# Query and key weights prepared at the end of phase A, operand loads split per block, and a regrouped output schedule in phase B

A Trainium2 kernel in Tile, reviewed for correctness before it was run.

## The reference

~~~python
import numpy as np
import jax
import jax.numpy as jnp
def _softmax(x, axis=-1):
    return jax.nn.softmax(x, axis=axis)
def _gelu(x):
    return jax.nn.gelu(x, approximate=True)
def _silu(x):
    return jax.nn.silu(x)
def _sigmoid(x):
    return jax.nn.sigmoid(x)
def _layernorm(x, axis=-1, eps=1e-5):
    m = jnp.mean(x, axis=axis, keepdims=True)
    v = jnp.var(x, axis=axis, keepdims=True)
    return (x - m) / jnp.sqrt(v + eps)
def _scatter_add(tgt, idx, src, axis=0):
    return tgt.at[idx].add(src)
def _segment_sum(src, seg, n):
    return jax.ops.segment_sum(src, seg, n)
kernel_name = 'mk_adj_resnorm_d2_adj_768_a76b01'
def setup_inputs(seed: int = 0):
    np.random.seed(seed)
    _w = jnp.asarray
    def _rec_inputs():
        import jax
        import jax.numpy as jnp
        _gk = jax.random.key(seed)
        x = -0.0005963 + 1.001 * jax.random.normal(jax.random.fold_in(_gk, 1), (128, 64, 768), jnp.float32)
        _w = (1.0 + jnp.arange(64, dtype=jnp.float32)) ** -0.5
        _w = _w / _w.mean()
        _pij = jnp.clip(0.125 * _w[:, None] * _w[None, :], 0.0, 1.0)
        _a = jax.random.uniform(jax.random.fold_in(_gk, 2), (128, 64, 64)) < _pij
        adj = _a
        return x, adj
    x, adj = _rec_inputs()
    def _L0_gnn_setup():
        import jax, jax.numpy as jnp
        import numpy as np
        ATT_HEAD = 12
        IN_DIM = 768
        OUT_DIM = IN_DIM // ATT_HEAD
        LEAKY_ALPHA = 0.2
        B, N = (8, 512)
        key = jax.random.key(seed)
        ks = jax.random.split(key, 8)
        feat_in = jax.random.normal(ks[0], (B, N, IN_DIM), dtype=jnp.float32)
        adj = jax.random.randint(ks[1], (B, N, N), 0, 2) > 0
        lim_W = float(np.sqrt(6.0 / (IN_DIM + OUT_DIM)))
        W = jax.random.uniform(ks[2], (ATT_HEAD, IN_DIM, OUT_DIM), minval=-lim_W, maxval=lim_W, dtype=jnp.float32)
        b = jnp.zeros((OUT_DIM,), dtype=jnp.float32)
        lim_w = float(np.sqrt(6.0 / (OUT_DIM + 1)))
        w_src = jax.random.uniform(ks[3], (ATT_HEAD, OUT_DIM, 1), minval=-lim_w, maxval=lim_w, dtype=jnp.float32)
        w_dst = jax.random.uniform(ks[4], (ATT_HEAD, OUT_DIM, 1), minval=-lim_w, maxval=lim_w, dtype=jnp.float32)
        std_H = float(np.sqrt(2.0 / (IN_DIM + IN_DIM)))
        H_w = jax.random.normal(ks[5], (IN_DIM, IN_DIM), dtype=jnp.float32) * std_H
        H_b = jax.random.normal(ks[6], (IN_DIM,), dtype=jnp.float32) * 0.01
        return {'feat_in': feat_in, 'adj': adj, 'W': W, 'b': b, 'w_src': w_src, 'w_dst': w_dst, 'H_w': H_w, 'H_b': H_b}
    _L0_gnn_all = _L0_gnn_setup()
    _L0_gnn_in = {k: v for k, v in _L0_gnn_all.items() if k in ('W', 'b', 'w_src', 'w_dst', 'H_w', 'H_b', )}
    del _L0_gnn_all
    def _L1_gnn_setup():
        import jax, jax.numpy as jnp
        import numpy as np
        B, S, H = (4, 2048, 768)
        NUM_HEADS = 6
        HEAD_SIZE = H // NUM_HEADS
        NEG = -9000000000000000.0
        def _heads(x):
            b, s, _ = x.shape
            return x.reshape(b, s, NUM_HEADS, HEAD_SIZE).transpose(0, 2, 1, 3)
        key = jax.random.key(seed)
        ks = jax.random.split(key, 10)
        seq_inputs = jax.random.normal(ks[0], (B, S, H), dtype=jnp.float32)
        gm = jax.random.randint(ks[1], (B, S, S), 0, 2) > 0
        graph_mask = gm | jnp.eye(S, dtype=bool)[None]
        sc = 1.0 / np.sqrt(H)
        Wq = jax.random.normal(ks[2], (H, H), dtype=jnp.float32) * sc
        bq = jnp.zeros((H,), dtype=jnp.float32)
        Wk = jax.random.normal(ks[3], (H, H), dtype=jnp.float32) * sc
        bk = jnp.zeros((H,), dtype=jnp.float32)
        Wv = jax.random.normal(ks[4], (H, H), dtype=jnp.float32) * sc
        bv = jnp.zeros((H,), dtype=jnp.float32)
        Wf = jax.random.normal(ks[5], (H, H), dtype=jnp.float32) * sc
        bf = jnp.zeros((H,), dtype=jnp.float32)
        return {'seq_inputs': seq_inputs, 'Wq': Wq, 'bq': bq, 'Wk': Wk, 'bk': bk, 'Wv': Wv, 'bv': bv, 'Wf': Wf, 'bf': bf, 'graph_mask': graph_mask}
    _L1_gnn_all = _L1_gnn_setup()
    _L1_gnn_in = {k: v for k, v in _L1_gnn_all.items() if k in ('Wq', 'bq', 'Wk', 'bk', 'Wv', 'bv', 'Wf', 'bf', )}
    del _L1_gnn_all
    return {
        "x": x,
        "adj": adj,
        "L0_gnn_W": _L0_gnn_in["W"],
        "L0_gnn_b": _L0_gnn_in["b"],
        "L0_gnn_w_src": _L0_gnn_in["w_src"],
        "L0_gnn_w_dst": _L0_gnn_in["w_dst"],
        "L0_gnn_H_w": _L0_gnn_in["H_w"],
        "L0_gnn_H_b": _L0_gnn_in["H_b"],
        "L1_gnn_Wq": _L1_gnn_in["Wq"],
        "L1_gnn_bq": _L1_gnn_in["bq"],
        "L1_gnn_Wk": _L1_gnn_in["Wk"],
        "L1_gnn_bk": _L1_gnn_in["bk"],
        "L1_gnn_Wv": _L1_gnn_in["Wv"],
        "L1_gnn_bv": _L1_gnn_in["bv"],
        "L1_gnn_Wf": _L1_gnn_in["Wf"],
        "L1_gnn_bf": _L1_gnn_in["bf"],
    }
def reference(x, adj, L0_gnn_W, L0_gnn_b, L0_gnn_w_src, L0_gnn_w_dst, L0_gnn_H_w, L0_gnn_H_b, L1_gnn_Wq, L1_gnn_bq, L1_gnn_Wk, L1_gnn_bk, L1_gnn_Wv, L1_gnn_bv, L1_gnn_Wf, L1_gnn_bf):
    import jax
    import jax.numpy as jnp
    def _L0_gnn_ref(feat_in, adj, W, b, w_src, w_dst, H_w, H_b):
        import jax, jax.numpy as jnp
        import numpy as np
        ATT_HEAD = 12
        IN_DIM = 768
        OUT_DIM = IN_DIM // ATT_HEAD
        LEAKY_ALPHA = 0.2
        B, N = (8, 512)
        h = jnp.einsum('bnd,ade->bane', feat_in, W)
        th = jnp.tanh(h)
        attn_src = jnp.einsum('bane,aeo->bano', th, w_src)
        attn_dst = jnp.einsum('bane,aeo->bano', th, w_dst)
        attn = attn_src + jnp.swapaxes(attn_dst, 2, 3)
        attn = jnp.where(attn >= 0, attn, LEAKY_ALPHA * attn)
        mask = ~adj[:, None, :, :]
        attn = jnp.where(mask, jnp.float32(-999.0), attn)
        attn = jax.nn.softmax(attn, axis=-1)
        feat_out = jnp.einsum('banm,bame->bane', attn, h) + b
        feat_out = jnp.swapaxes(feat_out, 1, 2).reshape(feat_in.shape[0], feat_in.shape[1], -1)
        feat_out = jax.nn.elu(feat_out)
        gate = jax.nn.sigmoid(feat_in @ H_w.T + H_b)
        return gate * feat_out + (1.0 - gate) * feat_in
    def _L1_gnn_ref(seq_inputs, Wq, bq, Wk, bk, Wv, bv, Wf, bf, graph_mask):
        import jax, jax.numpy as jnp
        import numpy as np
        B, S, H = (4, 2048, 768)
        NUM_HEADS = 6
        HEAD_SIZE = H // NUM_HEADS
        NEG = -9000000000000000.0
        def _heads(x):
            b, s, _ = x.shape
            return x.reshape(b, s, NUM_HEADS, HEAD_SIZE).transpose(0, 2, 1, 3)
        q = _heads(seq_inputs @ Wq + bq)
        k = _heads(seq_inputs @ Wk + bk)
        v = _heads(seq_inputs @ Wv + bv)
        scores = jnp.einsum('bhqd,bhkd->bhqk', q, k) / np.sqrt(HEAD_SIZE)
        bias = jnp.where(graph_mask, 0.0, NEG)[:, None]
        probs = jax.nn.softmax(scores + bias, axis=-1)
        ctx = jnp.einsum('bhqk,bhkd->bhqd', probs, v)
        ctx = ctx.transpose(0, 2, 1, 3).reshape(seq_inputs.shape[0], seq_inputs.shape[1], H)
        return ctx @ Wf + bf
    x = _layernorm(x + _L0_gnn_ref(x, adj, L0_gnn_W, L0_gnn_b, L0_gnn_w_src, L0_gnn_w_dst, L0_gnn_H_w, L0_gnn_H_b), axis=-1)
    x = _layernorm(x + _L1_gnn_ref(x, L1_gnn_Wq, L1_gnn_bq, L1_gnn_Wk, L1_gnn_bk, L1_gnn_Wv, L1_gnn_bv, L1_gnn_Wf, L1_gnn_bf, adj), axis=-1)
    return x
~~~

## The kernel before

This version passed the check below.

~~~python
import math
from contextlib import ExitStack
import concourse.bass as bass
import concourse.tile as tile
from concourse import mybir
from concourse._compat import with_exitstack
from concourse.masks import make_identity
F32 = mybir.dt.float32
U8 = mybir.dt.uint8
AF = mybir.ActivationFunctionType
ALU = mybir.AluOpType
AX = mybir.AxisListType
PSUM = bass.MemoryType.PSUM
DRAM = bass.MemoryType.DRAM
P = 128
N = 64
D = 768
KC = D // P
KH = KC // 2
HALF = D // 2
H0, E0 = 12, 64
H1, E1 = 6, 128
BANK = 512
EP = E0 + 2
LEAKY = 0.2
EPS = 1e-5
NEG = -float(2**60)
X11, X12, X21, X22, S1, S2, S3, S4 = range(8)
W11, W21, W22, T1, T2, T3, N4 = range(7)
TURNS = (
    ("P1", 0, X11, W11),
    ("P6", 1, S2, T2),
    ("P2", 0, X12, W21),
    ("P7", 1, S3, T3),
    ("P5", 2, S1, T1),
    ("P4", 1, X22, N4),
    ("P3", 2, S4, W22),
)
class Beat:
    def __init__(self):
        self.lines = []
        self.soon = []
        self.due = None
    def start(self, line, after=0):
        self.lines.append([after, line])
    def product(self, emit, then):
        emit()
        self.tick()
        self.due = then
    def tick(self):
        due, self.due = self.due, None
        soon, self.soon = self.soon, []
        if due:
            due()
        for work in soon:
            work()
        for line in list(self.lines):
            if line[0] > 0:
                line[0] -= 1
                continue
            wait = next(line[1], None)
            if wait is None:
                self.lines.remove(line)
            else:
                line[0] = wait - 1
    def until(self, there):
        while not there():
            self.tick()
    def drain(self):
        while self.due or self.soon or self.lines:
            self.tick()
@with_exitstack
def two_layers(
    ctx: ExitStack,
    tc: tile.TileContext,
    x: bass.AP,
    xT: bass.AP,
    adj: bass.AP,
    w0: bass.AP,
    b0: bass.AP,
    w_src: bass.AP,
    w_dst: bass.AP,
    h_w: bass.AP,
    h_b: bass.AP,
    wq: bass.AP,
    bq: bass.AP,
    wk: bass.AP,
    bk: bass.AP,
    wv: bass.AP,
    bv: bass.AP,
    wf: bass.AP,
    bf: bass.AP,
    out: bass.AP,
):
    nc = tc.nc
    n_tiles = x.shape[0] // P
    n_quads = n_tiles // 4
    n_pairs = n_tiles // 2
    beat = Beat()
    const = ctx.enter_context(tc.tile_pool(name="const", bufs=1))
    wpool = ctx.enter_context(tc.tile_pool(name="weights", bufs=3))
    dram = ctx.enter_context(tc.tile_pool(name="dram", bufs=1, space=DRAM))
    dense = ctx.enter_context(tc.tile_pool(name="dense", bufs=4, space=PSUM))
    tiny = ctx.enter_context(tc.tile_pool(name="tiny", bufs=3))
    def sb(pool, shape, tag, name, bufs=None, dtype=F32):
        return pool.tile(shape, dtype, tag=tag, name=name, bufs=bufs)
    ident = const.tile([P, P], F32, name="ident")
    make_identity(nc, ident)
    power = const.tile([P, 1], F32, name="power")
    nc.vector.memset(power, -0.5)
    three = const.tile([P, 1], F32, name="three")
    nc.vector.memset(three, 3.0)
    bv_sb = const.tile([P, KC], F32, name="bv_sb")
    bq_sb = const.tile([P, H1], F32, name="bq_sb")
    bk_sb = const.tile([P, H1], F32, name="bk_sb")
    def prepared(w, name, queue, engine):
        t = sb(wpool, [P, 7, KH, HALF], "w", name)
        blocks = w.rearrange("(k c p) (m n) -> k m p c n", k=2, p=P, m=2)
        for at, k, m in ((W11, 0, 0), (W21, 1, 0), (W22, 1, 1), (T3, 0, 1)):
            queue.dma_start(t[:, at], blocks[k, m])
        yield t
        engine.tensor_tensor(t[:, T1], t[:, T3], t[:, W11], ALU.subtract)
        yield
        engine.tensor_tensor(t[:, T2], t[:, W22], t[:, T1], ALU.subtract)
        yield
        engine.tensor_tensor(t[:, T3], t[:, W22], t[:, T3], ALU.subtract)
        engine.tensor_tensor(t[:, N4], t[:, W21], t[:, T2], ALU.subtract)
    def at_once(steps):
        t = next(steps)
        for _ in steps:
            pass
        return t
    def heads(ap, n):
        return ap.rearrange("p (h e) -> p h e", h=n)
    def over_heads(ap, n):
        return ap.unsqueeze(1).to_broadcast([P, n, ap.shape[1]])
    def per_head(ap, k):
        return ap.unsqueeze(2).to_broadcast([P, ap.shape[1], k])
    def row(w, name, pool):
        t = pool.tile([P, w.shape[0]], F32, name=name)
        nc.sync.dma_start(t, w.partition_broadcast(P))
        return t
    def sums_of_tokens(engine, s, b11, b12, b21, b22):
        engine.tensor_tensor(s[:, 0], b21, b22, ALU.add)
        engine.tensor_tensor(s[:, 1], s[:, 0], b11, ALU.subtract)
        yield 1
        engine.tensor_tensor(s[:, 2], b11, b21, ALU.subtract)
        engine.tensor_tensor(s[:, 3], b12, s[:, 1], ALU.subtract)
    def by_token(name, blocks, w, reads):
        sums = [sb(dense, [P, BANK], "dense", f"{name}{i}") for i in range(3)]
        begun = set()
        for what, to, xb, wb in TURNS:
            ps = sums[to][:, 0:HALF]
            def emit():
                for c in range(KH):
                    nc.tensor.matmul(
                        ps,
                        lhsT=blocks[xb][:, c, :],
                        rhs=w[:, wb, c, :],
                        start=(c == 0 and to not in begun),
                        stop=(c == KH - 1),
                        skip_group_check=True,
                    )
            read = reads[what]
            beat.product(emit, lambda read=read, ps=ps: read(ps))
            begun.add(to)
    def variance_to_scale(y, eps, name):
        stats = tiny.tile([P, 2, nc.vector.BN_STATS_DIM], F32, tag="stats", name=f"st_{name}")
        for i in range(2):
            nc.vector.bn_stats(stats[:, i, :], y[:, i * HALF : (i + 1) * HALF])
        mv = tiny.tile([P, nc.vector.BN_AGGR_DIM], F32, tag="mv", name=f"mv_{name}")
        nc.vector.bn_aggr(mv, stats.rearrange("p a b -> p (a b)"))
        rs = tiny.tile([P, 2], F32, tag="rs", name=f"rs_{name}")
        nc.vector.tensor_scalar(rs[:, 0:1], mv[:, 1:2], eps, None, ALU.add)
        nc.vector.tensor_scalar(rs[:, 1:2], mv[:, 0:1], -1.0, None, ALU.mult)
        yield rs
        nc.gpsimd.tensor_tensor(rs[:, 0:1], rs[:, 0:1], power, ALU.pow)
        nc.gpsimd.tensor_tensor(rs[:, 1:2], rs[:, 1:2], rs[:, 0:1], ALU.mult)
    x1_there = [dram.tile([P, D], F32, name=f"x1_there_{t}") for t in range(n_tiles)]
    v_there = [dram.tile([P, D], F32, name=f"v_there_{t}") for t in range(n_tiles)]
    ops_there = [dram.tile([P, 2, 7 * KH, P], F32, name=f"ops_there_{q}") for q in range(n_quads)]
    def phase_a(pa, ps_a, dst_pool):
        w0_sb = at_once(prepared(w0, "w0_sb", nc.scalar, nc.vector))
        def load_xT(p):
            t = sb(pa, [P, KC, 2, P], "xT", f"xT_{p}", 1)
            nc.sync.dma_start(t, xT[:, p])
            return [t[:, 0:KH, 0], t[:, KH:KC, 0], t[:, 0:KH, 1], t[:, KH:KC, 1]]
        def x_blocks(p):
            b = load_xT(p)
            s = sb(pa, [P, 4, KH, P], "sx", f"sx_{p}", 1)
            yield 3
            yield from sums_of_tokens(nc.gpsimd, s, *b)
            blocks[p] = b + [s[:, i] for i in range(4)]
        blocks = {}
        beat.start(x_blocks(0))
        w_dst_sb = row(w_dst, "w_dst_sb", pa)
        w_src_sb = row(w_src, "w_src_sb", pa)
        b0_sb = row(b0, "b0_sb", pa)
        h_b_sb = row(h_b, "h_b_sb", pa)
        h_w_sb = at_once(prepared(h_w, "h_w_sb", nc.scalar, nc.gpsimd))
        nc.sync.dma_start(bv_sb, bv.rearrange("(c p) -> p c", p=P))
        nc.sync.dma_start(bq_sb, bq.rearrange("(c p) -> p c", p=P))
        nc.sync.dma_start(bk_sb, bk.rearrange("(c p) -> p c", p=P))
        wv_sb = at_once(prepared(wv, "wv_sb", nc.scalar, nc.gpsimd))
        step_b = pa.tile([P, HALF], F32, name="step_b")
        nc.gpsimd.tensor_tensor(step_b, h_b_sb[:, 0:HALF], h_b_sb[:, HALF:D], ALU.subtract)
        def tmp(name):
            return sb(pa, [P, D], "tmp", name, 8)
        def part(name):
            return sb(pa, [P, HALF], "part", name, 8)
        def tiles_of(p):
            return 4 * (p // 2) + p % 2, 4 * (p // 2) + p % 2 + 2
        def hidden(p, A, B):
            for S in (A, B):
                t = S["t"]
                S["h"] = sb(pa, [P, H0, EP], "h", f"h_{t}", 3)
                S["th"] = tmp(f"th_{t}")
                nc.gpsimd.memset(S["h"][:, :, E0 : E0 + 1], 1.0)
            u = {}
            def h_of(S, m):
                return S["h"][:, 6 * m : 6 * m + 6, 0:E0]
            def th_of(S, m):
                return heads(S["th"][:, m * HALF : (m + 1) * HALF], 6)
            def half_done(S, m):
                beat.soon.append(lambda: nc.scalar.activation(th_of(S, m), h_of(S, m), AF.Tanh))
            def p1(ps):
                u[1] = part(f"h1_{p}")
                nc.scalar.copy(u[1], ps)
            def p6(ps):
                u[2] = part(f"h2_{p}")
                nc.vector.tensor_tensor(u[2], u[1], ps, ALU.add)
            def p2(ps):
                nc.scalar.copy(h_of(A, 0), heads(ps, 6))
                nc.scalar.activation(th_of(A, 0), heads(ps, 6), AF.Tanh)
            def p7(ps):
                u[3] = part(f"h3_{p}")
                nc.vector.tensor_tensor(u[3], u[1], ps, ALU.add)
            def p5(ps):
                nc.vector.tensor_tensor(h_of(B, 1), heads(u[3], 6), heads(ps, 6), ALU.add)
                half_done(B, 1)
            def p4(ps):
                nc.vector.tensor_tensor(h_of(B, 0), heads(u[1], 6), heads(ps, 6), ALU.add)
                half_done(B, 0)
                beat.start(attend(B), 1)
            def p3(ps):
                nc.vector.tensor_tensor(h_of(A, 1), heads(u[2], 6), heads(ps, 6), ALU.add)
                half_done(A, 1)
                beat.start(attend(A), 1)
            by_token(f"h_{p}_", blocks[p], w0_sb, dict(P1=p1, P2=p2, P3=p3, P4=p4, P5=p5, P6=p6, P7=p7))
        def gate(p, A, B):
            for S in (A, B):
                t = S["t"]
                S["g"] = sb(pa, [P, D], "gate", f"g_{t}", 2)
                S["x"] = sb(pa, [P, D], "x", f"x_{t}", 2)
                nc.sync.dma_start(S["x"], x[t * P : (t + 1) * P, :])
            u = {}
            def g_of(S, m):
                return S["g"][:, m * HALF : (m + 1) * HALF]
            def done(S):
                g = S["g"]
                def steps():
                    nc.scalar.activation(g, g, AF.Tanh, scale=0.5)
                    yield 1
                    S["xg"] = tmp(f"xg_{S['t']}")
                    nc.scalar.activation(S["xg"], g, AF.Identity, bias=three, scale=-1.0)
                    yield 1
                    nc.gpsimd.tensor_tensor(S["xg"], S["xg"], S["x"], ALU.mult)
                beat.start(steps(), 0)
            def p1(ps):
                u[1] = part(f"g1_{p}")
                nc.vector.tensor_tensor(u[1], h_b_sb[:, HALF:D], ps, ALU.add)
                def more():
                    u[4] = part(f"g4_{p}")
                    nc.gpsimd.tensor_tensor(u[4], u[1], step_b, ALU.add)
                beat.soon.append(more)
            def p6(ps):
                u[2] = part(f"g2_{p}")
                nc.vector.tensor_tensor(u[2], u[1], ps, ALU.add)
            def p2(ps):
                nc.vector.tensor_tensor(g_of(A, 0), h_b_sb[:, 0:HALF], ps, ALU.add)
            def p7(ps):
                u[3] = part(f"g3_{p}")
                nc.vector.tensor_tensor(u[3], u[1], ps, ALU.add)
            def p5(ps):
                nc.vector.tensor_tensor(g_of(B, 1), u[3], ps, ALU.add)
            def p4(ps):
                nc.vector.tensor_tensor(g_of(B, 0), u[4], ps, ALU.add)
                done(B)
            def p3(ps):
                nc.vector.tensor_tensor(g_of(A, 1), u[2], ps, ALU.add)
                done(A)
            by_token(f"g_{p}_", blocks[p], h_w_sb, dict(P1=p1, P2=p2, P3=p3, P4=p4, P5=p5, P6=p6, P7=p7))
        def value(p):
            A, B = tiles_of(p)
            u = {}
            def kept(t, m, name):
                r = part(name)
                to = v_there[t][:, m * HALF : (m + 1) * HALF]
                beat.soon.append(lambda: nc.sync.dma_start(to, r))
                return r
            def p1(ps):
                u[1] = part(f"v1_{p}")
                nc.scalar.copy(u[1], ps)
            def p6(ps):
                u[2] = part(f"v2_{p}")
                nc.vector.tensor_tensor(u[2], u[1], ps, ALU.add)
            def p2(ps):
                nc.scalar.copy(kept(A, 0, f"v11_{p}"), ps)
            def p7(ps):
                u[3] = part(f"v3_{p}")
                nc.vector.tensor_tensor(u[3], u[1], ps, ALU.add)
            def p5(ps):
                nc.vector.tensor_tensor(kept(B, 1, f"v22_{p}"), u[3], ps, ALU.add)
            def p4(ps):
                nc.vector.tensor_tensor(kept(B, 0, f"v21_{p}"), u[1], ps, ALU.add)
            def p3(ps):
                nc.vector.tensor_tensor(kept(A, 1, f"v12_{p}"), u[2], ps, ALU.add)
            by_token(f"v_{p}_", x1_blocks.pop(p), wv_sb, dict(P1=p1, P2=p2, P3=p3, P4=p4, P5=p5, P6=p6, P7=p7))
        def attend(S):
            t, h, th = S["t"], S["h"], S["th"]
            bc = tmp(f"bc_{t}")
            nc.gpsimd.tensor_tensor(bc, th, w_dst_sb, ALU.mult)
            yield 1
            dst = tiny.tile([P, H0], F32, tag="dst", name=f"dst_{t}")
            nc.vector.tensor_reduce(dst, heads(bc, H0), AX.X, ALU.add)
            yield 1
            there = sb(dst_pool, [P, H0], "dst", f"there_{t}", 4)
            nc.sync.dma_start(there, dst)
            for b in range(2):
                rows = slice(b * N, (b + 1) * N)
                nc.sync.dma_start(
                    bc[rows, :],
                    there[rows, :].rearrange("j h -> (j h)").partition_broadcast(N),
                )
            nc.gpsimd.tensor_tensor(th, th, w_src_sb, ALU.mult)
            yield 2
            src = tiny.tile([P, H0], F32, tag="src", name=f"src_{t}")
            nc.vector.tensor_reduce(src, heads(th, H0), AX.X, ALU.add)
            yield 1
            d = tmp(f"d_{t}")
            dh = heads(d, H0)
            nc.gpsimd.tensor_tensor(
                dh, bc.rearrange("p (j h) -> p h j", h=H0), over_heads(S["bias"], H0), ALU.add
            )
            yield 1
            m = tiny.tile([P, H0], F32, tag="m0", name=f"m0_{t}")
            nc.vector.tensor_reduce(m, dh, AX.X, ALU.max)
            nc.vector.tensor_tensor(m, m, src, ALU.add)
            nc.vector.scalar_tensor_tensor(m, m, LEAKY, m, ALU.mult, ALU.max)
            up = tiny.tile([P, H0], F32, tag="up", name=f"up_{t}")
            nc.vector.tensor_tensor(up, src, m, ALU.subtract)
            low = tiny.tile([P, H0], F32, tag="low", name=f"low_{t}")
            nc.vector.scalar_tensor_tensor(low, src, LEAKY, m, ALU.mult, ALU.subtract)
            nc.gpsimd.tensor_tensor(
                h[:, :, 0:E0], h[:, :, 0:E0], over_heads(b0_sb, H0), ALU.add
            )
            yield 1
            e = tmp(f"e_{t}")
            nc.vector.scalar_tensor_tensor(heads(e, H0), dh, LEAKY, per_head(low, N), ALU.mult, ALU.add)
            nc.vector.tensor_tensor(dh, dh, per_head(up, N), ALU.add)
            yield 1
            nc.scalar.activation(e, e, AF.Exp)
            nc.scalar.activation(d, d, AF.Exp)
            hx = sb(pa, [P, 6, EP], "hx", f"hx_{t}", 2)
            hp = h.rearrange("p (c r) e -> p r c e", r=2)
            nc.sync.dma_start(hx[0:N, :, 0 : E0 + 1], hp[N:P, 0, :, 0 : E0 + 1])
            nc.sync.dma_start(hx[N:P, :, 0 : E0 + 1], hp[0:N, 1, :, 0 : E0 + 1])
            yield 1
            nc.vector.tensor_tensor(d, d, e, ALU.max)
            yield 1
            sT_ps = sb(ps_a, [P, 2 * BANK], "turned", f"sT_ps_{t}", 1)
            for c in range(KC):
                nc.tensor.transpose(sT_ps[:, c * P : (c + 1) * P], d[:, c * P : (c + 1) * P], ident)
            yield 1
            sT = tmp(f"sT_{t}")
            nc.scalar.copy(sT, sT_ps[:, 0:D])
            yield 1
            f_ps = sb(ps_a, [P, 2 * BANK], "f", f"f_ps_{t}", 1)
            for hd in range(H0):
                r = hd % 2
                at = r * BANK + hd // 2 * EP
                for b in range(2):
                    rows = slice(r * N, (r + 1) * N)
                    nc.tensor.matmul(
                        f_ps[b * N : (b + 1) * N, at : at + E0 + 1],
                        lhsT=sT[rows, hd // 2 * P + b * N : hd // 2 * P + (b + 1) * N],
                        rhs=(h[rows, hd, 0 : E0 + 1] if r == b else hx[rows, hd // 2, 0 : E0 + 1]),
                        start=True,
                        stop=True,
                    )
                if hd == 5:
                    yield 1
            yield 1
            f_ps = f_ps.rearrange("p (r n) -> p r n", r=2)[:, :, 0 : 6 * EP]
            f_ps = f_ps.rearrange("p r (c e) -> p r c e", c=6)
            r = tiny.tile([P, 2, 6, 1], F32, tag="r0", name=f"r0_{t}")
            nc.vector.reciprocal(r, f_ps[:, :, :, E0 : E0 + 1])
            f = sb(pa, [P, D], "y", f"f_{t}", 3)
            nc.vector.tensor_tensor(
                f.rearrange("p (c r e) -> p r c e", r=2, c=6),
                f_ps[:, :, :, 0:E0],
                r.to_broadcast([P, 2, 6, E0]),
                ALU.mult,
            )
            e = tmp(f"elu_{t}")
            nc.vector.tensor_scalar(e, f, 0.0, None, ALU.min)
            yield 1
            nc.scalar.activation(e, e, AF.Exp)
            yield 1
            nc.vector.scalar_tensor_tensor(f, e, -1.0, f, ALU.add, ALU.max)
            nc.vector.scalar_tensor_tensor(f, S["g"], 1.0, f, ALU.add, ALU.mult)
            nc.vector.tensor_tensor(f, f, S["xg"], ALU.add)
            yield 1
            scale = variance_to_scale(f, 4.0 * EPS, f"0_{t}")
            rs = next(scale)
            yield 1
            next(scale, None)
            yield 1
            nc.scalar.activation(f, f, AF.Identity, bias=rs[:, 1:2], scale=rs[:, 0:1])
            yield 1
            nc.sync.dma_start(x1_there[t], f)
            x1T_ps = sb(ps_a, [P, 2 * BANK], "turned", f"x1T_ps_{t}", 1)
            for c in range(KC):
                nc.tensor.transpose(x1T_ps[:, c * P : (c + 1) * P], f[:, c * P : (c + 1) * P], ident)
            yield 1
            p, side = S["p"], S["side"]
            if p not in x1_all:
                x1_all[p] = sb(pa, [P, 8, KH, P], "x1b", f"x1b_{p}", 1)
            xo = x1_all[p]
            nc.scalar.copy(
                xo[:, 2 * side : 2 * side + 2].rearrange("p k c t -> p (k c t)"), x1T_ps[:, 0:D]
            )
            turned[p] = turned.get(p, 0) + 1
            if turned[p] == 2:
                yield 1
                yield from sums_of_tokens(nc.gpsimd, xo[:, S1 : S4 + 1], *[xo[:, i] for i in range(4)])
                x1_blocks[p] = [xo[:, i] for i in range(8)]
                yield 1
                there = ops_there[p // 2][:, p % 2]
                nc.sync.dma_start(there[:, 0 : 2 * KH], xo[:, 0:2].rearrange("p k c t -> p (k c) t"))
                nc.sync.dma_start(there[:, 2 * KH : 7 * KH], xo[:, 3:8].rearrange("p k c t -> p (k c) t"))
        x1_all, x1_blocks, turned = {}, {}, {}
        def masks(p, A, B):
            a8 = sb(pa, [P, 2, N], "a8", f"a8_{p}", 2, U8)
            q, i = p // 2, p % 2
            nc.sync.dma_start(a8, adj[:, q, i : i + 3 : 2, :])
            bias = sb(pa, [P, 2, N], "bias", f"bias_{p}", 2)
            nc.vector.tensor_scalar(bias, a8, 1.0, -NEG, ALU.subtract, ALU.mult)
            A["bias"], B["bias"] = bias[:, 0, :], bias[:, 1, :]
        beat.drain()
        for p in range(n_pairs):
            ta, tb = tiles_of(p)
            A = {"t": ta, "p": p, "side": 0}
            B = {"t": tb, "p": p, "side": 1}
            masks(p, A, B)
            beat.until(lambda: p in blocks)
            hidden(p, A, B)
            gate(p, A, B)
            blocks.pop(p)
            if p + 1 < n_pairs:
                beat.start(x_blocks(p + 1), 1)
            if p:
                beat.until(lambda: p - 1 in x1_blocks)
                value(p - 1)
        beat.until(lambda: n_pairs - 1 in x1_blocks)
        value(n_pairs - 1)
        beat.drain()
    with (
        tc.tile_pool(name="pa", bufs=1) as pa,
        tc.tile_pool(name="ps_a", bufs=1, space=PSUM) as ps_a,
        tc.tile_pool(name="dst_there", bufs=1, space=DRAM) as dst_pool,
        tc.manual_schedule(),
    ):
        phase_a(pa, ps_a, dst_pool)
    def phase_b(pb, ps_b):
        wq_sb = at_once(prepared(wq, "wq_sb", nc.scalar, nc.vector))
        wk_sb = at_once(prepared(wk, "wk_sb", nc.scalar, nc.gpsimd))
        wf_sb = at_once(prepared(wf, "wf_sb", nc.scalar, nc.gpsimd))
        bf_sb = row(bf, "bf_sb", pb)
        def last_bias():
            for m, parts in enumerate((((0, W11), (1, W21)), ((0, W11), (0, T1), (1, W22)))):
                ps = sb(dense, [P, BANK], "dense", f"bias_ps_{m}")[:, 0:HALF]
                steps = [(k * KH + c, wb, c) for k, wb in parts for c in range(KH)]
                for i, (at, wb, c) in enumerate(steps):
                    nc.tensor.matmul(
                        ps,
                        lhsT=bv_sb[:, at : at + 1].to_broadcast([P, P]),
                        rhs=wf_sb[:, wb, c, :],
                        start=(i == 0),
                        stop=(i == len(steps) - 1),
                    )
                to = bf_sb[:, m * HALF : (m + 1) * HALF]
                nc.vector.tensor_tensor(to, to, ps, ALU.add)
        def part(name):
            return sb(pb, [P, HALF], "part", name, 8)
        def load(q):
            Q = {"q": q}
            ops = sb(pb, [P, 7 * KH, 2, P], "ops", f"ops_{q}", 1)
            for i in range(2):
                nc.sync.dma_start(ops[:, :, i, :], ops_there[q][:, i])
            b = [ops[:, k * KH : (k + 1) * KH].rearrange("p c i t -> p c (i t)") for k in range(7)]
            Q["blocks"] = b[0:2] + [None] + b[2:7]
            a8 = sb(pb, [P, 4, N], "a8", f"a8b_{q}", 2, U8)
            nc.sync.dma_start(a8, adj[:, q])
            bias = sb(pb, [P, 4, N], "bias", f"biasb_{q}", 2)
            nc.vector.tensor_scalar(bias, a8, 1.0, -NEG, ALU.subtract, ALU.mult)
            Q["bias"] = bias
            Q["v"] = []
            for i in range(4):
                v = sb(pb, [P, 2, HALF], "v", f"v_{q}_{i}", 4)
                there = v_there[4 * q + i].rearrange("(b j) n -> j b n", b=2)
                for r in range(2):
                    nc.sync.dma_start(v[r * N : (r + 1) * N], there[:, :, r * HALF : (r + 1) * HALF])
                Q["v"].append(v)
            Q["c"] = [sb(pb, [P, 2, KH, 2, P], "cT", f"cT_{q}_{i}", 3) for i in range(2)]
            return Q
        def by_feature(name, blocks, w, f, b_sb, r):
            sums = [sb(dense, [P, BANK], "dense", f"{name}{i}") for i in range(3)]
            begun = set()
            lo, hi = b_sb[:, f : f + 1], b_sb[:, f + 3 : f + 4]
            T = 2 * P
            u = {}
            def more(i, ps):
                u[i] = part(f"{name}u{i}")[:, 0:T]
                nc.vector.tensor_tensor(u[i], u[1], ps, ALU.add)
            def p1(ps):
                u[1] = part(f"{name}u1")[:, 0:T]
                nc.scalar.copy(u[1], ps)
            def p2(ps):
                nc.scalar.activation(r[:, 0, 0:T], ps, AF.Identity, bias=lo)
            def p5(ps):
                nc.vector.scalar_tensor_tensor(r[:, 1, T : 2 * T], ps, hi, u[3], ALU.add, ALU.add)
            def p4(ps):
                nc.vector.scalar_tensor_tensor(r[:, 0, T : 2 * T], ps, lo, u[1], ALU.add, ALU.add)
            def p3(ps):
                nc.vector.scalar_tensor_tensor(r[:, 1, 0:T], ps, hi, u[2], ALU.add, ALU.add)
            reads = dict(P1=p1, P2=p2, P3=p3, P4=p4, P5=p5, P6=lambda ps: more(2, ps), P7=lambda ps: more(3, ps))
            for what, to, xb, wb in TURNS:
                ps = sums[to][:, 0:T]
                def emit():
                    for c in range(KH):
                        nc.tensor.matmul(
                            ps,
                            lhsT=w[:, wb, c, f * P : (f + 1) * P],
                            rhs=blocks[xb][:, c, :],
                            start=(c == 0 and to not in begun),
                            stop=(c == KH - 1),
                            skip_group_check=True,
                        )
                read = reads[what]
                beat.product(emit, lambda read=read, ps=ps: read(ps))
                begun.add(to)
        def slab(Q, f, qT, kT):
            q = Q["q"]
            s_ps = sb(ps_b, [P, 4, 2, N], "s", f"s_ps_{q}_{f}", 1)
            for r in range(2):
                for i in range(4):
                    for b in range(2):
                        at = slice(i * P + b * N, i * P + (b + 1) * N)
                        nc.tensor.matmul(
                            s_ps[b * N : (b + 1) * N, i, r, :],
                            lhsT=qT[:, r, at],
                            rhs=kT[:, r, at],
                            start=True,
                            stop=True,
                        )
            yield 1
            s = sb(pb, [P, 4, 2, N], "s", f"s_{q}_{f}", 2)
            s3 = s.rearrange("p i r j -> p (i r) j")
            nc.vector.tensor_tensor(
                s, s_ps, Q["bias"].unsqueeze(2).to_broadcast([P, 4, 2, N]), ALU.add
            )
            m = tiny.tile([P, 8], F32, tag="m1", name=f"m1_{q}_{f}")
            nc.vector.tensor_reduce(m, s3, AX.X, ALU.max)
            yield 1
            nc.vector.tensor_tensor(s3, s3, per_head(m, N), ALU.subtract)
            yield 1
            nc.scalar.activation(s, s, AF.Exp, scale=1.0 / math.sqrt(E1))
            yield 1
            d = tiny.tile([P, 8], F32, tag="d1", name=f"d1_{q}_{f}")
            nc.vector.tensor_reduce(d, s3, AX.X, ALU.add)
            rd = tiny.tile([P, 8], F32, tag="r1", name=f"r1_{q}_{f}")
            nc.vector.reciprocal(rd, d)
            yield 1
            nc.vector.tensor_tensor(s3, s3, per_head(rd, N), ALU.mult)
            yield 1
            sT_ps = sb(ps_b, [P, 4, P], "turned", f"sT1_ps_{q}_{f}", 1)
            for i in range(4):
                nc.tensor.transpose(sT_ps[:, i, :], s[:, i].rearrange("p r j -> p (r j)"), ident)
            yield 1
            sT = sb(pb, [P, 4, P], "sT", f"sT1_{q}_{f}", 2)
            nc.scalar.copy(sT, sT_ps)
            yield 1
            c_ps = sb(ps_b, [P, 2, 4, P], "c", f"c_ps_{q}_{f}", 1)
            for i in range(4):
                for r in range(2):
                    rows = slice(r * N, (r + 1) * N)
                    for b in range(2):
                        nc.tensor.matmul(
                            c_ps[:, r, i, b * N : (b + 1) * N],
                            lhsT=Q["v"][i][rows, b, f * E1 : (f + 1) * E1],
                            rhs=sT[rows, i, b * N : (b + 1) * N],
                            start=True,
                            stop=True,
                        )
            yield 1
            for i in range(2):
                to = Q["c"][i][:, :, f]
                src = c_ps.rearrange("p r (k i) t -> p r i k t", i=2)[:, :, i]
                (nc.scalar.copy if i == 0 else nc.vector.tensor_copy)(to, src)
        def operands(Q, i):
            q, c = Q["q"], Q["c"][i]
            s = sb(pb, [P, 4, KH, P], "sc", f"sc_{q}_{i}", 2)
            b = [c[:, 0, :, 0], c[:, 1, :, 0], c[:, 0, :, 1], c[:, 1, :, 1]]
            yield from sums_of_tokens(nc.vector, s, *b)
            Q["ob", i] = b + [s[:, k] for k in range(4)]
        def rows_of(Q, i):
            q = Q["q"]
            for k in range(2):
                t = 4 * q + 2 * k + i
                y = sb(pb, [P, D], "y", f"y_{t}", 4)
                nc.sync.dma_start(y, x1_there[t])
                Q["y", i, k] = y
            yield 2
            for k in range(2):
                y = Q["y", i, k]
                nc.gpsimd.tensor_tensor(y, y, bf_sb, ALU.add)
                yield 1
        def output(Q, i):
            q = Q["q"]
            ya, yb = Q["y", i, 0], Q["y", i, 1]
            lo, hi = slice(0, HALF), slice(HALF, D)
            u = {}
            name = f"o_{q}_{i}_"
            def with_rows(k, of, y, m):
                def work():
                    u[k] = part(f"{name}{k}")
                    nc.gpsimd.tensor_tensor(u[k], u[of], y[:, m], ALU.add)
                beat.soon.append(work)
            def p1(ps):
                u[1] = part(f"{name}1")
                nc.scalar.copy(u[1], ps)
                with_rows(4, 1, yb, lo)
            def p6(ps):
                u[2] = part(f"{name}2")
                nc.vector.tensor_tensor(u[2], u[1], ps, ALU.add)
                with_rows(5, 2, ya, hi)
            def p2(ps):
                nc.vector.tensor_tensor(ya[:, lo], ya[:, lo], ps, ALU.add)
            def p7(ps):
                u[3] = part(f"{name}3")
                nc.vector.tensor_tensor(u[3], u[1], ps, ALU.add)
                nc.vector.tensor_tensor(u[3], u[3], yb[:, hi], ALU.add)
            def p5(ps):
                nc.vector.tensor_tensor(yb[:, hi], u[3], ps, ALU.add)
            def p4(ps):
                nc.vector.tensor_tensor(yb[:, lo], u[4], ps, ALU.add)
                beat.start(normed(yb, 4 * q + 2 + i), 0)
            def p3(ps):
                nc.vector.tensor_tensor(ya[:, hi], u[5], ps, ALU.add)
                beat.start(normed(ya, 4 * q + i), 0)
            by_token(name, Q["ob", i], wf_sb, dict(P1=p1, P2=p2, P3=p3, P4=p4, P5=p5, P6=p6, P7=p7))
        def normed(y, t):
            scale = variance_to_scale(y, EPS, f"1_{t}")
            rs = next(scale)
            yield 1
            next(scale, None)
            yield 1
            nc.scalar.activation(y, y, AF.Identity, bias=rs[:, 1:2], scale=rs[:, 0:1])
            yield 1
            nc.sync.dma_start(out[t * P : (t + 1) * P, :], y)
        Q = load(0)
        last_bias()
        before = None
        for q in range(n_quads):
            for f in range(3):
                qT = sb(pb, [P, 2, 4 * P], "qT", f"qT_{q}_{f}", 1)
                by_feature(f"q_{q}_{f}_", Q["blocks"], wq_sb, f, bq_sb, qT)
                kT = sb(pb, [P, 2, 4 * P], "kT", f"kT_{q}_{f}", 1)
                if f == 2 and before:
                    beat.start(rows_of(before, 1))
                    beat.start(operands(before, 1))
                by_feature(f"k_{q}_{f}_", Q["blocks"], wk_sb, f, bk_sb, kT)
                beat.start(slab(Q, f, qT, kT), 1)
            Q["blocks"] = None
            if before:
                beat.until(lambda: ("ob", 1) in before)
                output(before, 1)
            beat.start(rows_of(Q, 0))
            beat.until(lambda: not any(g.__name__ == "slab" for w, g in beat.lines))
            beat.start(operands(Q, 0))
            beat.until(lambda: ("ob", 0) in Q)
            nxt = load(q + 1) if q + 1 < n_quads else None
            output(Q, 0)
            before, Q = Q, nxt
        beat.start(rows_of(before, 1))
        beat.start(operands(before, 1))
        beat.until(lambda: ("ob", 1) in before)
        output(before, 1)
        beat.drain()
    with (
        tc.tile_pool(name="pb", bufs=1) as pb,
        tc.tile_pool(name="ps_b", bufs=1, space=PSUM) as ps_b,
        tc.manual_schedule(),
    ):
        phase_b(pb, ps_b)
def kernel(**inputs):
    import numpy as np
    import concourse.bacc as bacc
    from concourse.bass_utils import run_bass_kernel_spmd
    def of(name, shape=None):
        a = np.asarray(inputs[name])
        return a if shape is None else a.reshape(shape)
    tokens = 128 * 64
    quads = tokens // P // 4
    arrays = {
        "x": of("x", (tokens, D)),
        "xT": of("x", (quads, 2, 2, P, KC, P)).transpose(5, 0, 2, 4, 1, 3).reshape(P, 2 * quads, KC, 2, P),
        "adj": of("adj").reshape(quads, 4, P, N).transpose(2, 0, 1, 3),
        "w0": of("L0_gnn_W").transpose(1, 0, 2).reshape(D, D),
        "b0": of("L0_gnn_b"),
        "w_src": of("L0_gnn_w_src", (D,)),
        "w_dst": of("L0_gnn_w_dst", (D,)),
        "h_w": of("L0_gnn_H_w").T,
        "h_b": of("L0_gnn_H_b"),
        "wq": of("L1_gnn_Wq"),
        "bq": of("L1_gnn_bq"),
        "wk": of("L1_gnn_Wk"),
        "bk": of("L1_gnn_bk"),
        "wv": of("L1_gnn_Wv"),
        "bv": of("L1_gnn_bv"),
        "wf": of("L1_gnn_Wf"),
        "bf": of("L1_gnn_bf"),
    }
    arrays = {f"in_{k}": np.ascontiguousarray(v) for k, v in arrays.items()}
    nc = bacc.Bacc("TRN2", target_bir_lowering=False, num_devices=1)
    args = [
        nc.dram_tensor(k, v.shape, mybir.dt.from_np(v.dtype), kind="ExternalInput").ap()
        for k, v in arrays.items()
    ]
    args.append(nc.dram_tensor("out", (tokens, D), F32, kind="ExternalOutput").ap())
    with tile.TileContext(nc) as tc:
        two_layers(tc, *args)
    r = run_bass_kernel_spmd(nc, [arrays], core_ids=[0])
    return r.results[0]["out"].reshape(128, N, D)
~~~

## The change

The change hides the start-up of the second layer behind the end of the first. The query and key weights are loaded into the slots that `w0` and `h_w` leave free, and their Strassen-like combinations are formed on GpSimd as a beat line while the last value product waits. In phase B each of the seven operand blocks becomes its own tile, so the next quad's block can load as soon as its last product has been issued. Both output halves of a quad are moved into the next quad's trips, which lets slabs, sums and outputs overlap.

~~~diff
--- before.py
+++ after.py
@@ -26,8 +26,9 @@
 EPS = 1e-5
 NEG = -float(2**60)
 X11, X12, X21, X22, S1, S2, S3, S4 = range(8)
 W11, W21, W22, T1, T2, T3, N4 = range(7)
+PLACES = {X11: 0, X12: 1, X22: 2, S1: 3, S2: 4, S3: 5, S4: 6}
 TURNS = (
     ("P1", 0, X11, W11),
     ("P6", 1, S2, T2),
     ("P2", 0, X12, W21),
@@ -178,8 +179,9 @@
         nc.gpsimd.tensor_tensor(rs[:, 1:2], rs[:, 1:2], rs[:, 0:1], ALU.mult)
     x1_there = [dram.tile([P, D], F32, name=f"x1_there_{t}") for t in range(n_tiles)]
     v_there = [dram.tile([P, D], F32, name=f"v_there_{t}") for t in range(n_tiles)]
     ops_there = [dram.tile([P, 2, 7 * KH, P], F32, name=f"ops_there_{q}") for q in range(n_quads)]
+    ready = {}
     def phase_a(pa, ps_a, dst_pool):
         w0_sb = at_once(prepared(w0, "w0_sb", nc.scalar, nc.vector))
         def load_xT(p):
             t = sb(pa, [P, KC, 2, P], "xT", f"xT_{p}", 1)
@@ -461,8 +463,11 @@
                 beat.start(x_blocks(p + 1), 1)
             if p:
                 beat.until(lambda: p - 1 in x1_blocks)
                 value(p - 1)
+        for name, w in (("wq_sb", wq), ("wk_sb", wk)):
+            ready[name] = prepared(w, name, nc.scalar, nc.gpsimd)
+            ready[name] = next(ready[name]), beat.start(ready[name], 6)
         beat.until(lambda: n_pairs - 1 in x1_blocks)
         value(n_pairs - 1)
         beat.drain()
     with (
@@ -472,10 +477,9 @@
         tc.manual_schedule(),
     ):
         phase_a(pa, ps_a, dst_pool)
     def phase_b(pb, ps_b):
-        wq_sb = at_once(prepared(wq, "wq_sb", nc.scalar, nc.vector))
-        wk_sb = at_once(prepared(wk, "wk_sb", nc.scalar, nc.gpsimd))
+        wq_sb, wk_sb = ready["wq_sb"][0], ready["wk_sb"][0]
         wf_sb = at_once(prepared(wf, "wf_sb", nc.scalar, nc.gpsimd))
         bf_sb = row(bf, "bf_sb", pb)
         def last_bias():
             for m, parts in enumerate((((0, W11), (1, W21)), ((0, W11), (0, T1), (1, W22)))):
@@ -492,15 +496,16 @@
                 to = bf_sb[:, m * HALF : (m + 1) * HALF]
                 nc.vector.tensor_tensor(to, to, ps, ALU.add)
         def part(name):
             return sb(pb, [P, HALF], "part", name, 8)
+        def load_block(q, k):
+            t = sb(pb, [P, KH, 2, P], f"ops{k}", f"ops_{q}_{k}", 1)
+            at = PLACES[k] * KH
+            for i in range(2):
+                nc.sync.dma_start(t[:, :, i, :], ops_there[q][:, i, at : at + KH, :])
+            return t.rearrange("p c i t -> p c (i t)")
         def load(q):
             Q = {"q": q}
-            ops = sb(pb, [P, 7 * KH, 2, P], "ops", f"ops_{q}", 1)
-            for i in range(2):
-                nc.sync.dma_start(ops[:, :, i, :], ops_there[q][:, i])
-            b = [ops[:, k * KH : (k + 1) * KH].rearrange("p c i t -> p c (i t)") for k in range(7)]
-            Q["blocks"] = b[0:2] + [None] + b[2:7]
             a8 = sb(pb, [P, 4, N], "a8", f"a8b_{q}", 2, U8)
             nc.sync.dma_start(a8, adj[:, q])
             bias = sb(pb, [P, 4, N], "bias", f"biasb_{q}", 2)
             nc.vector.tensor_scalar(bias, a8, 1.0, -NEG, ALU.subtract, ALU.mult)
@@ -511,11 +516,10 @@
                 there = v_there[4 * q + i].rearrange("(b j) n -> j b n", b=2)
                 for r in range(2):
                     nc.sync.dma_start(v[r * N : (r + 1) * N], there[:, :, r * HALF : (r + 1) * HALF])
                 Q["v"].append(v)
-            Q["c"] = [sb(pb, [P, 2, KH, 2, P], "cT", f"cT_{q}_{i}", 3) for i in range(2)]
             return Q
-        def by_feature(name, blocks, w, f, b_sb, r):
+        def by_feature(name, blocks, w, f, b_sb, r, then=None):
             sums = [sb(dense, [P, BANK], "dense", f"{name}{i}") for i in range(3)]
             begun = set()
             lo, hi = b_sb[:, f : f + 1], b_sb[:, f + 3 : f + 4]
             T = 2 * P
@@ -549,8 +553,10 @@
                         )
                 read = reads[what]
                 beat.product(emit, lambda read=read, ps=ps: read(ps))
                 begun.add(to)
+                if then:
+                    then(xb)
         def slab(Q, f, qT, kT):
             q = Q["q"]
             s_ps = sb(ps_b, [P, 4, 2, N], "s", f"s_ps_{q}_{f}", 1)
             for r in range(2):
@@ -603,8 +609,10 @@
                             start=True,
                             stop=True,
                         )
             yield 1
+            if f == 0:
+                Q["c"] = [sb(pb, [P, 2, KH, 2, P], "cT", f"cT_{q}_{i}", 3) for i in range(2)]
             for i in range(2):
                 to = Q["c"][i][:, :, f]
                 src = c_ps.rearrange("p r (k i) t -> p r i k t", i=2)[:, :, i]
                 (nc.scalar.copy if i == 0 else nc.vector.tensor_copy)(to, src)
@@ -668,36 +676,34 @@
             yield 1
             nc.scalar.activation(y, y, AF.Identity, bias=rs[:, 1:2], scale=rs[:, 0:1])
             yield 1
             nc.sync.dma_start(out[t * P : (t + 1) * P, :], y)
+        blocks = {xb: load_block(0, xb) for _, _, xb, _ in TURNS}
         Q = load(0)
         last_bias()
         before = None
-        for q in range(n_quads):
+        for q in range(n_quads + 1):
             for f in range(3):
-                qT = sb(pb, [P, 2, 4 * P], "qT", f"qT_{q}_{f}", 1)
-                by_feature(f"q_{q}_{f}_", Q["blocks"], wq_sb, f, bq_sb, qT)
-                kT = sb(pb, [P, 2, 4 * P], "kT", f"kT_{q}_{f}", 1)
-                if f == 2 and before:
-                    beat.start(rows_of(before, 1))
-                    beat.start(operands(before, 1))
-                by_feature(f"k_{q}_{f}_", Q["blocks"], wk_sb, f, bk_sb, kT)
-                beat.start(slab(Q, f, qT, kT), 1)
-            Q["blocks"] = None
-            if before:
-                beat.until(lambda: ("ob", 1) in before)
-                output(before, 1)
-            beat.start(rows_of(Q, 0))
-            beat.until(lambda: not any(g.__name__ == "slab" for w, g in beat.lines))
-            beat.start(operands(Q, 0))
-            beat.until(lambda: ("ob", 0) in Q)
-            nxt = load(q + 1) if q + 1 < n_quads else None
-            output(Q, 0)
-            before, Q = Q, nxt
-        beat.start(rows_of(before, 1))
-        beat.start(operands(before, 1))
-        beat.until(lambda: ("ob", 1) in before)
-        output(before, 1)
+                if q < n_quads:
+                    qT = sb(pb, [P, 2, 4 * P], "qT", f"qT_{q}_{f}", 1)
+                    by_feature(f"q_{q}_{f}_", blocks, wq_sb, f, bq_sb, qT)
+                if f < 2 and before:
+                    beat.start(operands(before, f))
+                    beat.start(rows_of(before, f))
+                if q < n_quads:
+                    kT = sb(pb, [P, 2, 4 * P], "kT", f"kT_{q}_{f}", 1)
+                    then = None
+                    if f == 2 and q + 1 < n_quads:
+                        then = lambda xb: blocks.update({xb: load_block(q + 1, xb)})
+                    by_feature(f"k_{q}_{f}_", blocks, wk_sb, f, bk_sb, kT, then)
+                    beat.start(slab(Q, f, qT, kT), 1)
+                if f < 2 and before:
+                    beat.until(lambda: ("ob", f) in before)
+                    output(before, f)
+            before = Q
+            if q + 1 < n_quads:
+                beat.until(lambda: not any(g.__name__ == "slab" for w, g in beat.lines))
+                Q = load(q + 1)
         beat.drain()
     with (
         tc.tile_pool(name="pb", bufs=1) as pb,
         tc.tile_pool(name="ps_b", bufs=1, space=PSUM) as ps_b,
~~~

## The check

The check is the build for the chip, then a run in the instruction-level simulator with its race detector on. The run must end, and the outputs must be finite and agree with the reference within bounds. The ways it can end:

A. it passes
B. a data race: two accesses to the same memory (SBUF, PSUM or DRAM) that nothing orders, a PSUM bank conflict among them
C. a semaphore race: a wait that different increments can meet, or an increment or clear that is not ordered with a wait and can change what the wait sees
D. deadlock or hang: instructions wait on each other for ever, whether the build finds the cycle, the simulator stops, or the run times out
E. NaN or inf turns up in an output or on the way
F. wrong values: finite, but they differ from the reference by more than the check allows
G. a read of memory that was never written or still holds another tile's data, or an access out of bounds
H. the build refuses the kernel: no space, an operand or instruction that the hardware rules do not allow, or a check of the builder such as low-precision accumulation
I. the chip stops the program with an error

## The review, before the run

**Least trusted: `prepared` run as a beat line.** Until now `prepared` was only exhausted by `at_once`, whose `for _ in steps: pass` ignores what is yielded. Now `beat.start(ready[name], 6)` hands the generator to `Beat.tick`, which gives the yielded value a meaning:

`wait = next(line[1], None)` / `if wait is None: self.lines.remove(line)`

After `yield t`, `prepared` uses a bare `yield` twice, and a bare `yield` delivers None. Trace for `wq_sb`:
- `next(ready[name])` makes the tile, issues four DMAs (W11, W21, W22 and the raw block in T3) and returns `t`.
- Six ticks count the delay down.
- The seventh tick resumes the generator. It writes T1 = T3 − W11, reaches the bare `yield`, and `wait` is None.
- The line is removed, and nothing resumes the generator again. `beat.drain()` sees no line left and ends normally.

The writes of T2, the final T3 (W22 − T3) and N4 are therefore never emitted, for `wq_sb` or `wk_sb`. Of seven sections, five are written (W11, W21, W22, T1 and a raw T3). T2 and N4 are not written at all. The other beat lines yield integers (`yield 1`, `yield 3`), so only these two are hit.

**What reads them.** In phase B, `by_feature("q_0_0_", blocks, wq_sb, ...)` follows `TURNS`. P1 reads W11. P6, the second product, reads `w[:, T2, c, ...]`. The pool has three "w" slots, held by `w0`, `h_w` and `wv`, so `wq_sb` sits on `w0_sb`'s bytes. Its T2 range was last written for `w0_sb` and never as part of `wq_sb`. That is a read of bytes still belonging to an earlier tile, which the simulator refuses. Without that refusal the result would be finite and wrong: stale T2 and N4, and T3 without its subtraction.

**Checked and found safe**
- Tuple line: the right side is evaluated before `ready[name]` is rebound, so `ready["wq_sb"][0]` is the tile.
- Weight slots: the last `hidden` and `gate` matmuls are emitted before the new DMAs, so reuse of those slots waits only on earlier work. `wf_sb` takes `wv`'s slot after the drain, and `at_once` completes it, so `last_bias` and `output` read written data.
- Space: seven tiles of 3·2·128·4 = 3072 B replace one of 21504 B, the same total.
- `PLACES`: the store writes `xo[:, 0:2]` then `xo[:, 3:8]`, which gives X11, X12, X22, S1..S4 at 0..6. All seven keys occur once in `TURNS`.
- Early reload: `then(xb)` runs after that block's matmuls of the last key product. The single-slot tile's DMA waits for them, and the block is not read again in that quad.
- `cT`, 3 slots: the new pair is first written in the last step of slab f = 0, about ten ticks after its start. `output(before, 0)` has by then issued its seven products, so the second new tile gets the first old one's slot.
- `v` and `bias`: `load(q + 1)` follows the wait for all slabs.
- `y`, last trip: `rows_of` allocates on tick 1, `ob` appears on tick 2, and the bias adds run on ticks 3 and 4. `u[4]` is formed on tick 5 and `ya` low is updated on tick 6, so every add comes first.
- Extra trip `q == n_quads`: only operands, rows and outputs run, and `before` is the last quad.
- PSUM: dense sums, `start` flags and bank use are unchanged. No manual semaphores are involved.
- Numerics: the block algebra is unchanged where the weights are complete.

No build-time space or operand problem and no slot cycle was found, so the unwritten weight sections are met first, at the second product of phase B.

Chances: A 2%, B 1%, C 0.5%, D 2%, E 2%, F 5%, G 86%, H 1%, I 0.5%.

Forecast: G.

## The result

The version read memory that it had not written, or went out of bounds.

~~~text
RuntimeError: Attempt to read data for sbuf tensor wq_sb_11158 (id: 1951) accessed memory that's potentially conflicting with
  - w0_sb_235 (line 107, id: 12)
~~~

## The repair

A later version passed the same check. Against the failing version:

~~~diff
--- before.py
+++ after.py
@@ -121,9 +121,9 @@
             queue.dma_start(t[:, at], blocks[k, m])
         yield t
         engine.tensor_tensor(t[:, T1], t[:, T3], t[:, W11], ALU.subtract)
-        yield
+        yield 1
         engine.tensor_tensor(t[:, T2], t[:, W22], t[:, T1], ALU.subtract)
-        yield
+        yield 1
         engine.tensor_tensor(t[:, T3], t[:, W22], t[:, T3], ALU.subtract)
         engine.tensor_tensor(t[:, N4], t[:, W21], t[:, T2], ALU.subtract)
     def at_once(steps):
@@ -503,8 +503,8 @@
             for i in range(2):
                 nc.sync.dma_start(t[:, :, i, :], ops_there[q][:, i, at : at + KH, :])
             return t.rearrange("p c i t -> p c (i t)")
-        def load(q):
-            Q = {"q": q}
+        def load(Q):
+            q = Q["q"]
             a8 = sb(pb, [P, 4, N], "a8", f"a8b_{q}", 2, U8)
             nc.sync.dma_start(a8, adj[:, q])
             bias = sb(pb, [P, 4, N], "bias", f"biasb_{q}", 2)
@@ -517,7 +517,6 @@
                 for r in range(2):
                     nc.sync.dma_start(v[r * N : (r + 1) * N], there[:, :, r * HALF : (r + 1) * HALF])
                 Q["v"].append(v)
-            return Q
         def by_feature(name, blocks, w, f, b_sb, r, then=None):
             sums = [sb(dense, [P, BANK], "dense", f"{name}{i}") for i in range(3)]
             begun = set()
@@ -616,7 +615,13 @@
                 to = Q["c"][i][:, :, f]
                 src = c_ps.rearrange("p r (k i) t -> p r i k t", i=2)[:, :, i]
                 (nc.scalar.copy if i == 0 else nc.vector.tensor_copy)(to, src)
+            if f == 2:
+                Q["done"] = True
+                if q + 1 < n_quads:
+                    load(quads[q + 1])
         def operands(Q, i):
+            while not Q.get("done"):
+                yield 1
             q, c = Q["q"], Q["c"][i]
             s = sb(pb, [P, 4, KH, P], "sc", f"sc_{q}_{i}", 2)
             b = [c[:, 0, :, 0], c[:, 1, :, 0], c[:, 0, :, 1], c[:, 1, :, 1]]
@@ -678,9 +683,10 @@
             yield 1
             nc.sync.dma_start(out[t * P : (t + 1) * P, :], y)
         blocks = {xb: load_block(0, xb) for _, _, xb, _ in TURNS}
-        Q = load(0)
+        quads = {q: {"q": q} for q in range(n_quads)}
+        Q, before = quads[0], None
+        load(Q)
         last_bias()
-        before = None
         for q in range(n_quads + 1):
             for f in range(3):
                 if q < n_quads:
@@ -699,10 +705,7 @@
                 if f < 2 and before:
                     beat.until(lambda: ("ob", f) in before)
                     output(before, f)
-            before = Q
-            if q + 1 < n_quads:
-                beat.until(lambda: not any(g.__name__ == "slab" for w, g in beat.lines))
-                Q = load(q + 1)
+            before, Q = Q, quads.get(q + 1)
         beat.drain()
     with (
         tc.tile_pool(name="pb", bufs=1) as pb,
~~~

## Which parts matter

Each of these was run through the same check:

- only the part of the repair at lines 124 to 126 (from `yield`) of the failing version: read memory that it had not written, or went out of bounds ("RuntimeError: Attempt to read data for sbuf tensor cT_15_0_19833 (id: 3221) accessed memory that's potentially conflicting with /   - cT_13_1_18716 (line 107, id: 3058)")
- only the part of the repair at lines 681 to 683 (from `Q = load(0)`) of the failing version: was refused by the build ("ValueError: Slice must be None, int, slice, DynSlice, or RuntimeValue /   line 750, in kernel: two_layers(tc, *args) /   line 713, in two_layers: phase_b(pb, ps_b)")
- the repair without its part at lines 124 to 126 (from `yield`) of the failing version: read memory that it had not written, or went out of bounds, as before
- the repair without its part at lines 506 to 507 (from `def load(q):`) of the failing version: was refused by the build ("ValueError: Slice must be None, int, slice, DynSlice, or RuntimeValue /   line 752, in kernel: two_layers(tc, *args) /   line 715, in two_layers: phase_b(pb, ps_b)")
- the repair without its part at lines 520 to 520 (from `return Q`) of the failing version: passed the check

## Why

**The first fault.** `prepared` is a generator with two bare yields, one after the T1 step and one after the T2 step. While `at_once` exhausted it, what these two yields gave was ignored. The change runs it as a beat line, `ready[name] = next(ready[name]), beat.start(ready[name], 6)`. `Beat.tick` gives the value a meaning: `wait = next(line[1], None)` and then `if wait is None:` followed by `self.lines.remove(line)`. A bare yield therefore looks like an exhausted generator.

For `wq_sb` the events are these:
- The four DMAs fill W11, W21, W22 and a raw T3.
- After six ticks of delay the line is resumed once, and T1 is written.
- The bare yield returns None and the line is dropped.
- T2, the subtracted T3 and N4 are never emitted. `beat.drain()` finds no line left and ends normally.

`wk_sb` suffers the same.

The "w" tag has three slots, and `wq_sb` takes the one that `w0_sb` held. In phase B, product P1 reads W11, which is written. P6, the second product, reads T2, where the last writer was `w0_sb`. This fits the message, which sets `wq_sb_11158` against `w0_sb_235`. The message does not name the section; T2 follows from `TURNS`.

**The second fault, hidden behind the first.** With only the two yields repaired, the run stops at a read of `cT_15_0_19833` that conflicts with `cT_13_1`. There are 8192 / 128 / 4 = 16 quads, so quad 15 is the last. The old loop waited for every slab before `operands(Q, 0)` on every trip. The change puts that wait under `if q + 1 < n_quads:`, so nothing waits for the slabs after quad 15.

Slab f = 2 of quad 15 starts with a delay of one tick and has ten steps, so its copies into `Q["c"]` come on the eleventh tick. Trip q = 16 skips the feature products and starts `operands(before, 0)` at once. On the first tick of `beat.until`, its first add reads `c[:, 0, :, 1]` and `c[:, 1, :, 1]` over all three f. Slab f = 1 has had twenty-one ticks by then (seven from `output(before, 1)`, fourteen from the f = 2 products) and is done, so only the f = 2 part is unwritten.

The slots agree: counted from zero, `cT_15_0` is tile 30 and `cT_13_1` is tile 27, three apart with three slots.

**The repair.** `yield 1` in place of the two bare yields keeps the line alive, and all seven sections are written. This cures the first fault. Without it the failure is as before; with it alone the second fault appears, so it is needed and not enough.

The second fault is met by `Q["done"] = True` in the last step of slab f = 2 and by `while not Q.get("done"):` in `operands`. The copies are then emitted before the sums that read them, which is also a cure. No run isolates these lines; their part is read from the code and from the message.

The `quads` dictionary, the `load(Q)` signature and the call of `load` from the slab are a rearrangement. The refused runs, with a `Slice must be None` error, show only that signature and callers must change together. Removing the `return Q` deletion from the repair still passes, so that line has nothing to do with either fault. A smaller second repair would be to move `beat.until(...)` out of the `if`, so that it also runs after quad 15 (not run).

## On a chip

Both faults would do harm on a chip. The query products would use T2 and N4 left by `w0_sb`, the key products those left by `h_w_sb`, both with an unsubtracted T3, and the last quad's sums would use f = 2 parts left by older tiles such as `cT_13_1`, so the results would be finite and wrong with nothing in the code to signal it. This rests on the code, where the missing or late writes are plain; nothing was run on a chip.

## The review in hindsight

The letter, the cause and the tile were right. What decided it was following the value of a bare `yield` through `wait = next(line[1], None)` instead of trusting that a generator which worked under `at_once` works under `Beat.start`. Counting the three "w" slots then named `w0_sb` as the earlier owner, as the message does.

There is a real flaw. The review closed the last trip with "only operands, rows and outputs run, and `before` is the last quad", and never asked whether that quad's slabs had finished. Its line "`load(q + 1)` follows the wait for all slabs" is true, but it did not go on to note that the wait stands under `if q + 1 < n_quads:`. The diff shows the old wait without that condition. Counting ticks for slab f = 2 of quad 15, eleven to its copies against one to the first add in `operands`, would have shown the second unwritten read before any run.

## What to carry to other kernels

When a generator moves from one driver to another, check what the new driver does with each yielded value; here a bare yield meant "finished", and the remaining writes silently vanished. When a wait moves inside a condition, trace the trip on which the condition is false and find what then orders the last trip's writers before its readers. A run stops at the first refused read, so finding one fault does not clear the later code: repairing only the yields exposed a second unwritten read, of the last of the sixteen quads.
